# A change to a kernel

A Trainium2 kernel in raw Bass. Each change is traced through the code before it is run; then its result is given, and at the end why.

## The inputs

From the reference program:

~~~python
kernel_name = 'mk_macaron_d1_jaxref_r8_9a9d88'
~~~

The reference program's inputs, by name, type and shape:

~~~text
L0_attn_X: float32 [16, 256, 256]
L0_attn_Wq: float32 [256, 512]
L0_attn_Wk: float32 [256, 256]
L0_attn_Wv: float32 [256, 256]
L0_attn_Wo: float32 [512, 256]
L0_ffn_w_norm: float32 [256]
L0_ffn_w_router: float32 [256, 32]
L0_ffn_w_gate: float32 [32, 256, 176]
L0_ffn_w_up: float32 [32, 256, 176]
L0_ffn_w_down: float32 [32, 176, 256]
L0_ffn_sw_gate: float32 [256, 704]
L0_ffn_sw_up: float32 [256, 704]
L0_ffn_sw_down: float32 [704, 256]
L0_ffn_w_shared_gate: float32 [256, 1]
~~~

## The kernel

This version passes the check below. Parts that the changes do not touch are left out, as marked.

~~~python
from contextlib import ExitStack
import numpy as np
import concourse.bass as bass
from concourse import mybir
P = 128
F32 = mybir.dt.float32
F32R = mybir.dt.float32r
BF16 = mybir.dt.bfloat16
I32 = mybir.dt.int32
U32 = mybir.dt.uint32
ALU = mybir.AluOpType
ACT = mybir.ActivationFunctionType
AX = mybir.AxisListType
SEQS, SEQ, C = 16, 256, 256
T = SEQS * SEQ
KC = C // P
HEADS, KV_HEADS, HD = 16, 8, 32
REP = HEADS // KV_HEADS
E, TOPK, FE = 32, 4, 176
FS = 704
CAP = 128
LN_EPS, RMS_EPS = 1e-5, 1e-6
BLK = 512
NB = T // BLK
TJ = BLK // P
MT = 6
LAST = FS - 5 * P
GU = 2 * MT - 1
RW = E + 2
PAD = P
# ... lines 31 to 37 left out
HELD_X = 4
ZW = C + E
HELD_F = 3
TILES = T // P
# ... lines 42 to 44 left out
class Stage:
    def __init__(self, signals):
        self.signals = signals
# ... lines 48 to 54 left out
def split_matmul(nc, out, w_hi, w_lo, x_hi, x_lo, first, last):
    nc.tensor.matmul(out, w_hi, x_hi, start=first, stop=False)
    nc.tensor.matmul(out, w_lo, x_hi, start=False, stop=False)
    return nc.tensor.matmul(out, w_hi, x_lo, start=False, stop=last)
class SharedWeights:
    def __init__(self, nc, m, ins, sb, sem):
        self.ins, self.m, self.nc = ins, m, nc
        self.gate = sb("raw_gate", [P, KC, FS], F32)
        self.up = sb("raw_up", [P, KC, FS], F32)
        self.down = sb("raw_down", [P, MT, C], F32)
        self.gu_loaded = sem("raw_gu_loaded")
        self.down_loaded = sem("raw_down_loaded")
        self.hi_made = sem("shared_hi_made")
# ... lines 68 to 83 stand in the diff
        self.gu_total = len(self.gu_splits)
# ... lines 85 to 105 stand in the diff
        dve.wait_ge(self.down_hi_made, 1)
        for hi, lo, raw in self.down_splits:
            dve.tensor_tensor(lo, raw, hi.bitcast(F32), ALU.subtract).then_inc(self.lo_made, 1)
        dve.tensor_copy(self.m.down_lo[LAST:P, MT - 1, :], self.m.zeros[LAST:P, 0:C]).then_inc(self.lo_made, 1)
class AttentionWeights:
    def __init__(self, nc, m, ins, sb, sem):
        self.ins, self.m = ins, m
# ... lines 113 to 115 left out
        self.loaded = sem("attention_loaded")
        self.hi_made = sem("attention_hi_made")
        self.splits = []
    def list_splits(self):
        m = self.m
        for k in range(KC):
            for group in range(2):
                for r in range(REP):
                    q = self.q[:, k, :].rearrange("p (g j r d) -> p g r j d", g=2, r=REP, d=HD)[:, group, r]
                    n = REP * group + r
                    hi = m.qk_hi[:, k, n, :].rearrange("p (j d) -> p j d", d=HD)
                    lo = m.qk_lo[:, k, n, :].rearrange("p (j d) -> p j d", d=HD)
# ... lines 128 to 131 left out
    def load_tables(self, sp):
        self.n_loads = 2 + 4 * 4 + 3
        for dst, src in ((self.m.cos[:], self.ins["cos"]), (self.m.sin[:], self.ins["sin"])):
            sp.dma_start(dst, src).then_inc(self.loaded, 16)
    def load_projections(self, sp):
        for dst, name in ((self.q, "Wq"), (self.k, "Wk"), (self.v, "Wv")):
            sp.dma_start(dst[:], self.ins[name].rearrange("(k p) n -> p k n", p=P)).then_inc(self.loaded, 16)
        wo = self.ins["Wo"].rearrange("(g j r d) n -> g r j d n", g=2, r=REP, d=HD)
        for group in range(2):
            for r in range(REP):
                for j in range(4):
                    sp.dma_start(self.m.o[j * HD:(j + 1) * HD, REP * group + r, :], wo[group, r, j]
                                 ).then_inc(self.loaded, 16)
    def high_part(self, act, n):
        if n == 0:
            act.wait_ge(self.loaded, 16 * self.n_loads)
        hi, lo, raw = self.splits[n]
        act.copy(hi, raw).then_inc(self.hi_made, 1)
    def low_part(self, dve, n):
        hi, lo, raw = self.splits[n]
        dve.wait_ge(self.hi_made, n + 1)
        dve.tensor_tensor(lo, raw, hi.bitcast(F32), ALU.subtract)
class Front:
    def __init__(self, nc, m, src, sb, sem):
        self.m, self.src = m, src
# ... lines 157 to 162 left out
        self.half = sb("half", [P, HELD_F, TJ], F32)
# ... lines 164 to 176 left out
    def load(self, sp, b):
        q = b % HELD_F
        sp.dma_start(self.blocks[q], self.src[bass.ds(b * BLK, BLK), :].rearrange("(j p) c -> p j c", p=P)
                     ).then_inc(self.x_loaded[q], 16)
    def step(self, dve, ins, apart=False):
# ... lines 182 to 191 left out
    def statistics(self, dve, b):
        for j in range(TJ):
            ins = self.read(dve, b, j)
        self.variances(dve, b, ins)
    def variances(self, dve, b, ins):
        q = b % HELD_F
        self.step(dve, ins, apart=True)
# ... lines 199 to 202 left out
        self.step(dve, dve.tensor_scalar(var_in[:, q, 0, :], var, LN_EPS, None, ALU.add))
        self.step(dve, dve.reciprocal(var_in[:, q, 1, :], var_in[:, q, 0, :]))
        self.step(dve, dve.tensor_tensor(var_in[:, q, 1, :], var_in[:, q, 1, :], var, ALU.mult))
        dve.tensor_scalar(var_in[:, q, 1, :], var_in[:, q, 1, :], RMS_EPS, None, ALU.add).then_inc(self.vars_ready, 1)
    def scales(self, pool, b):
        q = b % HELD_F
        pool.wait_ge(self.vars_ready, b + 1)
        pool.tensor_tensor(self.rstd[:, q], self.var_in[:, q], self.m.neg_half[:], ALU.pow).then_inc(self.rstd_ready, 1)
        pool.tensor_scalar(self.back[:, q], self.moments[:, q, :, 0], -1.0, None, ALU.mult)
        pool.wait_ge(self.rstd_ready, b + 1)
        pool.tensor_tensor(self.z_scale[:, q], self.rstd[:, q, 0], self.rstd[:, q, 1], ALU.mult)
        pool.tensor_scalar(self.half[:, q], self.rstd[:, q, 0], 0.5, None, ALU.mult).then_inc(self.factors_ready, 1)
        pool.wait_ge(self.factors_ready, b + 1)
# ... lines 216 to 297 stand in the diff
        def sb(name, shape, dt, scope=ctx):
            return scope.enter_context(nc.sbuf_tensor(f"{name}_{tag}", shape, dt))
        def psum(name, shape):
            return ctx.enter_context(nc.psum_tensor(f"{name}_{tag}", shape, F32))
        signals = []
        begun = {}
        def sem(name, total=0):
            if name not in m.shared:
                m.shared[name] = (nc.alloc_semaphore(name=name), total)
                signals.append(m.shared[name][0])
                begun[signals[-1]] = 0
            else:
                begun[m.shared[name][0]] = m.shared[name][1]
            return m.shared[name][0]
        def reached(engine, signal, value):
            engine.wait_ge(signal, begun.get(signal, 0) + value)
# ... lines 314 to 318 left out
        LEAD = 18
# ... lines 320 to 328 left out
        gathered_rows = sb("rows", [P, HELD_ROWS, ZW], F32)
# ... lines 330 to 335 left out
        weights, attention_weights = None, None
        with ExitStack() as until_routed:
# ... lines 338 to 342 left out
            if attention_next:
                weights = SharedWeights(nc, m, ins, lambda name, shape, dt: sb(name, shape, dt, until_routed), sem)
# ... lines 345 to 357 left out
        base = sb("base", [P, HELD_X, TJ, C], F32)
# ... lines 359 to 378 left out
        silu = sb("silu", [P, 2, BLK], F32)
        act_gu = sb("act_gu", [P, 2, BLK], F32)
        a_hi = sb("a_hi", [P, MT, BLK], F32R)
# ... lines 382 to 389 stand in the diff
        base = [base[:, n] for n in range(HELD_X)] + [base_fourth[:]]
        back = [x[:, 0], x[:, 1], spare[:, 0], spare[:, 1]]
        zT = [psum(f"zT{k}", [P, BLK]) for k in range(KC)]
        small = psum("small", [P, BLK])
        logits = small[:, 0:TJ * RW].rearrange("p (j e) -> p j e", e=RW)
        upto = small[:, 256:256 + P]
# ... lines 396 to 426 left out
        gu_ready = sem("gu_ready", GU * NB)
        silu_ready = sem("silu_ready", MT * NB)
        prod_ready = sem("prod_ready", MT * NB)
        a_hi_ready = sem("a_hi_ready", MT * NB)
        a_lo_ready = sem("a_lo_ready", MT * NB)
# ... lines 432 to 465 left out
        def pieces_beside(e):
            first = LEAD + 2 * e + e // 2
# ... lines 468 to 488 left out
        def make_z(r, pieces=range(TJ)):
# ... lines 490 to 493 left out
            for j in pieces:
                nc.scalar.activation(z[:, q, j, :], front.blocks[h][:, j, :], ACT.Identity,
                                     bias=front.z_shift[:, h, j:j + 1],
                                     scale=front.z_scale[:, h, j:j + 1]).then_inc(z_ready, 1)
        def x_hi_parts(r):
# ... lines 499 to 501 left out
            for k in range(KC):
                reached(act, zT_ready, r * KC + k + 1)
                nc.scalar.activation(x_hi[h][:, k, :], zT[k][:], ACT.Copy, scale=m.w_norm[:, k:k + 1]).then_inc(hi_ready, 1)
        def x_lo_parts(r):
            for k in range(KC):
                reached(dve, hi_ready, r * KC + k + 1)
                dve.scalar_tensor_tensor(out=x_lo[held(r)][:, k, :], in0=zT[k][:], scalar=m.w_norm[:, k:k + 1],
                                         in1=x_hi[held(r)][:, k, :].bitcast(F32), op0=ALU.mult,
                                         op1=ALU.subtract).then_inc(lo_ready, 1)
        def input_split(pe):
            reached(pe, lo_ready, KC)
        def on_sync(sp, before, following):
# ... lines 514 to 521 left out
            def store_z(r):
                reached(sp, z_ready, TJ * (r + 1))
                sp.dma_start(block_rows(m.z_rows, r)[:, :, 0:C], z[:, r % 2]).then_inc(z_stored[r % 2], 16)
            def store_probs(r):
                reached(sp, probs_ready, r + 1)
                sp.dma_start(block_rows(m.z_rows, r)[:, :, C:ZW], probs[:, r % 2]).then_inc(probs_stored[r % 2], 16)
            def store_base(r):
                reached(sp, base_ready, TJ * (r + 1))
                sp.dma_start(block_rows(acc, r), base[held(r)]).then_inc(base_stored, 16)
            def store_out(b):
# ... lines 532 to 535 left out
                sp.dma_start(block_rows(acc, b), base[held(b)]).then_inc(out_stored[held(b)], 16)
# ... lines 537 to 550 left out
            def load_gate_up(e):
                for half, name in enumerate(("w_gate", "w_up")):
                    sp.dma_start(w_gu[:, e % HELD_W, half, :, :], ins[name][e].rearrange("(p k) f -> p k f", k=KC)
                                 ).then_inc(w_gu_loaded[e % HELD_W], 16)
            def load_down(e):
                sp.dma_start(w_down[:, e % HELD_W, :, :], ins["w_down"][e].rearrange("(p k) n -> p k n", k=2)
                             ).then_inc(w_down_loaded[e % HELD_W], 16)
            def slot(b, f, r, s):
# ... lines 559 to 568 left out
                store_counts(r)
                if r == NB - 1:
                    load_ranks()
                if s is not None and s + 1 < NB:
# ... lines 573 to 579 stand in the diff
            if before:
                before.wait_stored(sp)
            if attention_weights:
                attention_weights.load_tables(sp)
# ... lines 584 to 590 left out
            for e in range(HELD_W):
                load_gate_up(e)
                load_down(e)
            for e in range(HELD_W, E):
# ... lines 595 to 597 left out
                load_down(e)
# ... lines 599 to 617 left out
        def on_gpsimd(pool, before, following):
            def make_base(r):
                q = r % HELD_F
                reached(pool, front.scales_ready, r + 1)
                if MERGED <= r < NB - 1:
                    reached(pool, out_stored[held(r)], 16)
                for j in range(TJ):
                    pool.tensor_scalar(base[held(r)][:, j, :], front.blocks[q][:, j, :], front.base_scale[:, q, j:j + 1],
                                       front.base_shift[:, q, j:j + 1], ALU.mult, ALU.add).then_inc(base_ready, 1)
            def gather(e):
# ... lines 628 to 630 left out
                pool.indirect_dma_start(
                    out=gathered_rows[:, n, :], out_offset=None, in_=m.z_rows,
                    in_offset=bass.IndirectOffsetOnAxis(ap=slots[:, e:e + 1], axis=0),
                    bounds_check=last_row, oob_is_err=False).then_inc(gathered[n], 16)
            def add(e):
                at_least(pool, added, 16 * e)
                reached(pool, y_scaled, e + 1)
                pool.indirect_dma_start(
                    out=acc, out_offset=bass.IndirectOffsetOnAxis(ap=slots[:, e:e + 1], axis=0),
# ... lines 640 to 645 stand in the diff
                make_base(0)
                make_base(1)
                make_base(2)
            else:
                make_base(0)
                front.scales(pool, 1)
                make_base(1)
                weights.high_down(pool)
                front.scales(pool, 2)
                make_base(2)
            for r in range(3, NB - 2):
                front.scales(pool, r)
                make_base(r)
            for r in range(NB - 2, NB):
                front.scales(pool, r)
            for r in range(NB - 2, NB):
                make_base(r)
            for q in range(2):
                reached(pool, z_stored[q], 16 * (NB // 2))
# ... lines 665 to 670 stand in the diff
            for e in range(E):
                add(e)
                if e + HELD_ROWS < E:
                    gather(e + HELD_ROWS)
        def on_tensor(pe, before, following):
            def turn_logits(r):
                reached(pe, lT_taken, r + 1)
                at_least(pe, counted, r)
                for j in range(TJ):
                    last = nc.tensor.transpose(logits[:, j, :], logitsT[0:RW, j * P:(j + 1) * P], m.ident[0:RW, 0:RW])
                last.then_inc(logits_ready, 1)
            def count(r):
                reached(pe, chosen_ready, r + 1)
                for j in range(TJ):
                    at = slice(j * E, (j + 1) * E)
                    for k in range(TOPK):
                        last = nc.tensor.matmul(upto[at, :], chosen[:, j * TOPK + k, :], m.upto[:], start=k == 0,
                                                stop=k == TOPK - 1)
                last.then_inc(pos_ready, 1)
            def tile_starts():
                reached(pe, counted, NB)
                reached(pe, rank_loaded, 16 * 4)
                nc.tensor.matmul(starts, m.earlier[:], rank[:, :, P - 1], start=True, stop=True).then_inc(starts_ready, 1)
            def find(r):
                reached(pe, in_tile_ready, 1)
                at_least(pe, lists_ready, r if r > 4 else r - 1)
                for n in range(4):
                    g, e = divmod(r * 4 + n, E8)
                    at = slice(g * TILES, (g + 1) * TILES)
                    last = nc.tensor.matmul(listed(r)[:, n, :], in_tile[at, e, :], rank[at, e, :], start=True, stop=True)
                last.then_inc(listed_ready, 1)
# ... lines 702 to 708 stand in the diff
                    elif (c - behind) % 2 == 0:
                        reached(pe, silu_ready, b * MT + (c - behind) // 2 + 1)
                    else:
                        reached(pe, prod_ready, b * MT + (c - behind) // 2 + 1)
                last = split_matmul(nc, gu_bank(b, c)[:], m.gu_hi[:, k, c, :], m.gu_lo[:, k, c, :],
# ... lines 714 to 716 left out
            def down_proj(b, j, mts):
                bank = down_bank(b, j)
                if mts[0] == 0:
# ... lines 720 to 725 left out
                    if weights and b == 0 and j == 0:
                        reached(pe, weights.lo_made, weights.total)
                at = slice(j * P, (j + 1) * P)
# ... lines 729 to 831 left out
            def turn_products(e):
                reached(pe, prod_done, e + 1)
                reached(pe, xT_copied, min(e + 2, E))
                for k in range(2):
                    last = nc.tensor.transpose(prodT_ps[:, k, :], prod[:, e % 2, k:FE:2], m.ident[:])
# ... lines 837 to 844 left out
                for k in range(2):
                    last = nc.tensor.matmul(y_ps, prodT[:, e % 2, k, :], w_down[:, n, k, :], start=k == 0, stop=k == 1)
                last.then_inc(y_ready, 1)
# ... lines 848 to 854 stand in the diff
                slot(b, *ROUTES[b])
            lead()
            turn_rows(0)
# ... lines 858 to 873 left out
        def on_scalar(act, before, following):
            def take_logits(r):
                reached(act, lT_ready, r + 1)
                at_least(act, logits_ready, r)
                nc.scalar.copy(logitsT[0:RW, :], zT[0][0:RW, :]).then_inc(lT_taken, 1)
            def exponentials(r):
# ... lines 880 to 884 left out
                nc.scalar.activation(warm[:], m.w_norm[:, 0:1], ACT.Silu).then_inc(warmed, 1)
            def silu_of(b, mt):
# ... lines 887 to 891 left out
                else:
                    nc.scalar.activation(silu[LAST:P, mt % 2, :], bank[0:LAST, :], ACT.Silu).then_inc(silu_ready, 1)
            def a_hi_part(b, mt):
# ... lines 895 to 897 left out
                nc.scalar.copy(a_hi[rows_, mt, :], act_gu[rows_, mt % 2, :]).then_inc(a_hi_ready, 1)
# ... lines 899 to 949 left out
            def followup(p):
                if p < LAST_PIECE:
                    b, i = piece_of(p)
                    if i < GU * HALVES and i % 4 == 1:
# ... lines 954 to 965 left out
                at_least(act, added, 16 * (e - HELD_Y + 1))
                nc.scalar.activation(y[:, e % HELD_Y, :], y_ps, ACT.Copy,
                                     scale=gathered_rows[:, e % HELD_ROWS, C + e:C + e + 1]).then_inc(y_scaled, 1)
# ... lines 969 to 978 stand in the diff
            for b in range(1, MERGED):
                slot(b, *ROUTES[b])
            for p in range(0, LEAD):
# ... lines 982 to 994 left out
        def on_vector(dve, before, following):
            def step(ins_, apart=False):
                front.step(dve, ins_, apart)
            def statistics(r):
                if r < NB:
                    front.statistics(dve, r)
# ... lines 1001 to 1031 left out
            def take_counts(r):
                reached(dve, pos_ready, r + 1)
                at_least(dve, counts_stored[r % 2], 16 * (r // 2))
                dve.tensor_copy(counts[:, r % 2, :], upto).then_inc(counted, 1)
# ... lines 1036 to 1046 left out
            def list_tiles():
# ... lines 1048 to 1050 left out
                dve.tensor_copy(rank[:, :, P - 1], m.tile_f[:].to_broadcast([P, E8])).then_inc(in_tile_ready, 1)
            def list_experts(r):
# ... lines 1053 to 1062 left out
                dve.scalar_tensor_tensor(out=slots[:, r * 4:(r + 1) * 4], in0=token[:, s], scalar=-float(P),
                                         in1=local[:, s], op0=ALU.add, op1=ALU.add).then_inc(lists_ready, 1)
# ... lines 1065 to 1075 left out
            def a_lo_part(b, mt):
                reached(dve, a_hi_ready, b * MT + mt + 1)
                if mt < MT - 1:
                    dve.tensor_tensor(a_lo[:, mt, :], act_gu[:, mt % 2, :], a_hi[:, mt, :].bitcast(F32),
                                      ALU.subtract).then_inc(a_lo_ready, 1)
                else:
                    dve.tensor_tensor(a_hi[LAST:P, mt, :], act_gu[0:LAST, mt % 2, :], a_hi[0:LAST, mt, :].bitcast(F32),
                                      ALU.subtract).then_inc(a_lo_ready, 1)
            def outputs(b, half):
# ... lines 1085 to 1092 left out
                for j in (2 * half, 2 * half + 1):
                    if b < MERGED or b == NB - 1:
                        under = base[h] if b < MERGED else back[b - MERGED]
                        dve.scalar_tensor_tensor(out=base[h][:, j, :], in0=down_bank(b, j), scalar=half_gate[:, b, j:j + 1],
                                                 in1=under[:, j, :], op0=ALU.mult, op1=ALU.add).then_inc(out_ready, 1)
# ... lines 1098 to 1100 left out
            def combine(b):
                reached(dve, reloaded[b - MERGED], 16)
                dve.tensor_tensor(base[held(b)], base[held(b)], back[b - MERGED], ALU.add).then_inc(combined, 1)
# ... lines 1104 to 1182 left out
            def followup(p):
# ... lines 1184 to 1188 left out
                if 1 <= p <= LAST_PIECE:
# ... lines 1190 to 1197 left out
                    for half in range(2):
                        if i == ends[half]:
                            outputs(b, half)
            def copy_rows(e):
                reached(dve, xT_ready, e + 1)
                at_least(dve, gu_done, e - 1)
                for k in range(KC):
                    last = dve.tensor_scalar(xT[:, e % 2, k, :], xT_ps[:, k, :], m.w_norm_pairs[:, k:k + 1], None,
# ... lines 1206 to 1212 left out
                reached(dve, prodT_ready, e + 1)
                at_least(dve, y_ready, e - 1)
                dve.tensor_copy(prodT[:, e % 2], prodT_ps).then_inc(prodT_copied, 1)
# ... lines 1216 to 1225 stand in the diff
            lead()
            copy_rows(0)
            for e in range(E):
                if e + 1 < E:
                    copy_rows(e + 1)
                first, *middle, last_piece = pieces_beside(e)
                followup(first)
# ... lines 1233 to 1253 left out
        stage.on_sync, stage.on_gpsimd, stage.on_tensor = on_sync, on_gpsimd, on_tensor
        stage.on_scalar, stage.on_vector = on_scalar, on_vector
        stage.two_banks_taken, stage.all_banks_taken = two_banks_taken, all_banks_taken
        stage.turn, stage.make_z, stage.x_hi_parts, stage.x_lo_parts = turn, make_z, x_hi_parts, x_lo_parts
        stage.front, stage.input_split = front, input_split
        return stage
def attention(nc, m, src, dst, before):
    ctx = ExitStack()
    with ctx:
        def sb(name, shape, dt):
            return ctx.enter_context(nc.sbuf_tensor(f"{name}_at", shape, dt))
        def psum(name, shape):
            return ctx.enter_context(nc.psum_tensor(f"{name}_at", shape, F32))
        signals = []
        def sem(name):
            signals.append(nc.alloc_semaphore(name=f"{name}_at"))
            return signals[-1]
        QT = SEQ // P
# ... lines 1272 to 1274 left out
        JH = 4
# ... lines 1276 to 1350 left out
        sp, pe, act, pool, dve = nc.sync, nc.tensor, nc.scalar, nc.gpsimd, nc.vector
        def load_norm(sp, b):
            q = b % HELD
            at_least(sp, stored[q], 16 * (b // HELD))
            sp.dma_start(xn[:, q], seq_rows(src, b)).then_inc(xn_loaded[q], 16)
# ... lines 1356 to 1366 left out
        def project(b, q, n, halves=(0, 1)):
# ... lines 1368 to 1373 left out
            for c in halves:
                for k in range(KC):
# ... lines 1376 to 1379 left out
                    else:
                        at = slice(c * P, (c + 1) * P)
# ... lines 1382 to 1412 left out
        def denominators(b, g):
            pe.wait_ge(summed, b * GROUPS + g + 1)
            at_least(pe, den_taken, b * GROUPS + g)
            for of_both in (False, True):
                for j in range(JH):
                    if of_both:
                        weights = both[:, g, j]
                    else:
                        weights = probs[:, QT * g, j].rearrange("p (r s) -> p r s", r=REP)[:, :, 0:P]
                    at = slice(of_both * P, (of_both + 1) * P)
# ... lines 1423 to 1425 left out
        def output(b):
# ... lines 1427 to 1429 left out
            for t in range(QT):
                for g in range(GROUPS):
                    if t == 0 and g == 1:
                        pe.wait_ge(y_lo_ready, b * GROUPS + GROUPS)
                    for r in range(REP):
                        at = slice(r * SEQ + t * P, r * SEQ + (t + 1) * P)
# ... lines 1436 to 1439 left out
        def tensor_slot(b, q, behind=True, ahead=True, further=True, following=None):
# ... lines 1441 to 1478 left out
        def aT_hi_part(b):
            act.wait_ge(aT_ready, b + 1)
            at_least(act, piece_ready, 4 * b)
            nc.scalar.copy(aT_hi[:], pj[0][:]).then_inc(aT_hi_ready, 1)
        def copy_v(b, q):
            act.wait_ge(piece_ready, 4 * b + 4)
            at_least(act, pv_done, UNITS * (b - 1))
            nc.scalar.copy(v[:, q], pj[PIECE_BANK[3]][:]).then_inc(v_copied, 1)
# ... lines 1487 to 1498 left out
        def take_values(b, g, engine=act, copy=nc.scalar.copy):
# ... lines 1500 to 1503 left out
            copy(pv_sb[:, g, :], pv[:]).then_inc(taken, 1)
        def y_hi_part(b, g, engine=act, copy=nc.scalar.copy):
            engine.wait_ge(y_ready, b * GROUPS + g + 1)
            at_least(engine, out_ready, b)
            copy(y_hi[:, g, :], y[:, g, :]).then_inc(y_hi_ready, 1)
        def scalar_slot(b, q, held, behind=True, ahead=True, further=True, following=None):
# ... lines 1510 to 1535 left out
        def root(b):
            pool.wait_ge(var_ready, b + 1)
            at_least(pool, a_ready, b)
            pool.tensor_tensor(rstd[:], var_in[:], m.neg_half[:, 0, 0:QT], ALU.pow).then_inc(rstd_ready, 1)
# ... lines 1540 to 1547 left out
        def rope_sum(b, q, n):
            c = 2 * ((n - 1) % PIECES)
            pool.wait_ge(sin_done, b * PIECES + n + 1)
            pool.tensor_tensor(roped[:, q, c:c + 2, :], by_cos[:, n], by_sin[:, n], ALU.add).then_inc(roped_ready, 1)
        def causal(b, u):
# ... lines 1553 to 1555 left out
            pool.affine_select(out=diag, in_=diag, compare_op=ALU.is_ge, fill=m.zero_reg, base=0,
                               pattern=[[0, JH], [0, REP], [1, P]], channel_multiplier=-1).then_inc(probs_ready, 1)
# ... lines 1558 to 1585 left out
        def statistics(b):
            q = b % HELD
            at_least(dve, shift_ready, b)
            dve.wait_ge(xn_loaded[q], 16 * (b // HELD + 1))
            for t in range(QT):
                ins = dve.bn_stats(stats[:, t, :], xn[:, q, t, :])
            ins.then_inc(stat, 1)
            wait_apart(dve, stat, b * 2 + 1, marks)
            for t in range(QT):
                ins = dve.bn_aggr(moments[:, t, :], stats[:, t, :])
            ins.then_inc(stat, 1)
            dve.wait_ge(stat, b * 2 + 2)
            dve.tensor_scalar(var_in[:], moments[:, :, 1], LN_EPS, None, ALU.add).then_inc(var_ready, 1)
# ... lines 1599 to 1608 left out
        def add_tiles(b, g):
# ... lines 1610 to 1613 left out
            first = probs[:, QT * g].rearrange("p j (r s) -> p j r s", r=REP)[:, :, :, P:SEQ]
# ... lines 1615 to 1635 left out
        def vector_slot(b, following=None):
            behind, further = b > 0, b + 2 < SEQS
# ... lines 1638 to 1754 left out
        def on_sync(sp, before, following):
            for b in range(SEQS):
                if b == SEQS - 4:
                    sp.wait_ge(o_lo_ready, 1)
                    for n in range(4):
                        sp.wait_ge(stored[n], 16)
                    for n in range(4, HELD):
                        sp.wait_ge(stored[n], 32)
                    for n in range(HELD_F):
                        following.front.load(sp, n)
                store(b)
                if b + HELD < SEQS:
                    load_norm(sp, b + HELD)
        def on_tensor(pe, before, following):
            before.two_banks_taken(pe)
            tensor_slot(0, 0, behind=False)
            with pe.Fori(0, SEQS // 2 - 2) as i:
                for q in range(2):
                    tensor_slot(i * 2 + (q + 1), 1 - q)
            tensor_slot(SEQS - 3, 1)
            tensor_slot(SEQS - 2, 0, further=False)
            tensor_slot(SEQS - 1, 1, ahead=False, further=False, following=following)
        def on_scalar(act, before, following):
            scalar_slot(0, 0, 2, behind=False)
            nc.scalar.copy(o_hi[:], m.o[:]).then_inc(o_hi_ready, 1)
            with act.Fori(0, (SEQS - 4) // HELD) as i:
                for n in range(1, HELD + 1):
                    scalar_slot(i * HELD + n, n % 2, (n + 2) % HELD)
            scalar_slot(SEQS - 3, 1, (SEQS - 1) % HELD)
            scalar_slot(SEQS - 2, 0, 0, further=False, following=following)
            scalar_slot(SEQS - 1, 1, 0, ahead=False, further=False, following=following)
        def on_gpsimd(pool, before, following):
            m.zero_reg = pool.to_reg(0.0)
            root(0)
            root(1)
            for n in range(PIECES):
                rope_sin(0, n)
                rope_sum(0, 0, n)
            gpsimd_slot(0, 0)
            with pool.Fori(0, SEQS // 2 - 2) as i:
                for q in range(2):
                    gpsimd_slot(i * 2 + (q + 1), 1 - q)
            gpsimd_slot(SEQS - 3, 1)
            gpsimd_slot(SEQS - 2, 0, further=False, following=following)
            gpsimd_last_slot(following)
        def on_vector(dve, before, following):
            vector_slot(0)
            dve.wait_ge(o_hi_ready, 1)
            dve.tensor_tensor(o_lo[:], m.o[:], o_hi[:].bitcast(F32), ALU.subtract).then_inc(o_lo_ready, 1)
            for b in range(1, SEQS - 3):
                vector_slot(b)
            for b in range(SEQS - 3, SEQS - 1):
                vector_slot(b, following)
            vector_last_slot(following)
# ... lines 1809 to 1817 left out
        stage.on_sync, stage.on_gpsimd, stage.on_tensor = on_sync, on_gpsimd, on_tensor
        stage.on_scalar, stage.on_vector = on_scalar, on_vector
        return stage
def build(nc, ins, out):
    m = Memory()
    ctx = ExitStack()
    with ctx:
        def sb(name, shape, dt):
            return ctx.enter_context(nc.sbuf_tensor(name, shape, dt))
        m.gu_hi = sb("gu_hi", [P, KC, GU, P], F32R)
        m.gu_lo = sb("gu_lo", [P, KC, GU, P], F32R)
        m.down_hi = sb("down_hi", [P, MT, C], F32R)
        m.down_lo = sb("down_lo", [P, MT, C], F32R)
        m.router_hi = sb("router_hi", [P, KC, P], F32R)
        m.router_lo = sb("router_lo", [P, KC, P], F32R)
# ... lines 1833 to 1837 left out
        m.w_norm = sb("w_norm", [P, KC], F32)
        m.w_norm_pairs = sb("w_norm_pairs", [P, KC], F32)
        m.zeros = sb("zeros", [P, ZW], F32)
        m.cos = sb("cos", [P, SEQ], F32)
        m.sin = sb("sin", [P, SEQ], F32)
        m.ident = sb("ident", [P, P], F32)
        m.upto = sb("upto", [P, P], BF16)
        m.earlier = sb("earlier", [P, P], BF16)
        m.slot_f = sb("slot_f", [P, P], F32)
        m.part_f = sb("part_f", [P, 1], F32)
        m.pad_f = sb("pad_f", [P, 1], F32)
        m.tile_f = sb("tile_f", [P, 1], F32)
        m.ones_f = sb("ones_f", [P, HD], F32)
        m.neg_half = sb("neg_half", [P, 2, TJ], F32)
        m.iota_e = sb("iota_e", [P, E], F32)
        m.z_rows = nc.dram_tensor("z_rows", [T + PAD, ZW], F32, kind="Internal").ap()
        m.counts = nc.dram_tensor("counts", [TILES, E, P], BF16, kind="Internal").ap()
        m.acc1 = nc.dram_tensor("acc1", [T + PAD, C], F32, kind="Internal").ap()
        m.x2 = nc.dram_tensor("x2", [T, C], F32, kind="Internal").ap()
        m.acc2 = out
        m.shared = {}
        def run(*stages):
            in_order = list(zip(stages, (None, *stages), (*stages[1:], None)))
            with nc.Block() as block:
                @block.sync
                def _(sp):
                    for stage, before, following in in_order:
                        stage.on_sync(sp, before, following)
                @block.gpsimd
                def _(pool):
                    for stage, before, following in in_order:
                        stage.on_gpsimd(pool, before, following)
                @block.tensor
                def _(pe):
                    for stage, before, following in in_order:
                        stage.on_tensor(pe, before, following)
                @block.scalar
                def _(act):
                    for stage, before, following in in_order:
                        stage.on_scalar(act, before, following)
                @block.vector
                def _(dve):
                    for stage, before, following in in_order:
                        stage.on_vector(dve, before, following)
        def tools(stack, signals, tag):
            def sem(name):
                signals.append(nc.alloc_semaphore(name=f"{name}_{tag}"))
                return signals[-1]
            return lambda name, shape, dt: stack.enter_context(nc.sbuf_tensor(f"{name}_{tag}", shape, dt)), sem
        fronts = Stage([])
        with ExitStack() as first:
            front = Front(nc, m, ins["X"], *tools(first, fronts.signals, "f1"))
            ffn_before = ffn(nc, m, "1", m.acc1, front, ins, attention_next=True)
        with ExitStack() as second:
            front = Front(nc, m, m.x2, *tools(second, fronts.signals, "f2"))
# ... lines 1893 to 1908 left out
def kernel(**inputs):
# ... lines 1910 to 1915 left out
    ins = {name: nc.dram_tensor(f"in_{name}", a.shape, mybir.dt.from_np(a.dtype), kind="ExternalInput").ap()
# ... lines 1917 to 1921 left out
~~~

## The check

Each version is built for the chip and then run in the instruction-level simulator with its race detector on. The run must end, and the outputs must be finite and agree with the reference within bounds. A version can fail by a data race, a semaphore race, a deadlock, NaN or inf, wrong values, a read of memory that it has not written, or a refusal by the build. The simulator fills memory that was never written with NaN and refuses most reads of bytes that still belong to an earlier tile.

## Change 1, to the kernel above

~~~diff
--- before.py
+++ after.py
@@ -68,16 +68,12 @@
         self.down_hi_made = sem("shared_down_hi_made")
         self.lo_made = sem("shared_lo_made")
         self.gu_splits, self.down_splits = [], []
-        g, u = self.gate[:], self.up[:]
-        for c in range(GU):
-            mt = c // 2
-            if mt < MT - 1:
-                src = (g, u)[c % 2][:, :, mt * P:(mt + 1) * P]
-                self.gu_splits.append((m.gu_hi[:, :, c, :], m.gu_lo[:, :, c, :], src))
-            else:
-                for half, src in enumerate((g, u)):
-                    at = slice(half * LAST, (half + 1) * LAST)
-                    self.gu_splits.append((m.gu_hi[:, :, c, at], m.gu_lo[:, :, c, at], src[:, :, mt * P:FS]))
+        for half, raw in enumerate((self.gate[:], self.up[:])):
+            for mt in range(MT - 1):
+                c = 2 * mt + half
+                self.gu_splits.append((m.gu_hi[:, :, c, :], m.gu_lo[:, :, c, :], raw[:, :, mt * P:(mt + 1) * P]))
+            at = slice(half * LAST, (half + 1) * LAST)
+            self.gu_splits.append((m.gu_hi[:, :, GU - 1, at], m.gu_lo[:, :, GU - 1, at], raw[:, :, (MT - 1) * P:FS]))
         self.down_splits.append((m.down_hi[:, 0:MT - 1, :], m.down_lo[:, 0:MT - 1, :], self.down[:, 0:MT - 1, :]))
         self.down_splits.append((m.down_hi[0:LAST, MT - 1, :], m.down_lo[0:LAST, MT - 1, :],
                                  self.down[0:LAST, MT - 1, :]))
@@ -85,21 +81,23 @@
         self.total = self.gu_total + len(self.down_splits) + 1
     def load_gate(self, sp):
         sp.dma_start(self.gate[:], self.ins["sw_gate"].rearrange("(k p) f -> p k f", p=P)).then_inc(self.gu_loaded, 16)
-    def load_rest(self, sp):
+    def load_up(self, sp):
         sp.dma_start(self.up[:], self.ins["sw_up"].rearrange("(k p) f -> p k f", p=P)).then_inc(self.gu_loaded, 16)
+    def load_down(self, sp):
         sp.dma_start(self.down[:, 0:MT - 1, :], self.ins["sw_down"][0:(MT - 1) * P, :].rearrange("(c p) n -> p c n", p=P)
                      ).then_inc(self.down_loaded, 16)
         for at in (slice(0, LAST), slice(LAST, P)):
             sp.dma_start(self.down[at, MT - 1, :], self.ins["sw_down"][(MT - 1) * P:FS, :]).then_inc(self.down_loaded, 16)
-    def high_gate_up(self, act):
-        act.wait_ge(self.gu_loaded, 32)
-        for hi, lo, raw in self.gu_splits:
+    def high_gate_up(self, act, first, behind):
+        act.wait_ge(self.gu_loaded, 16 if behind <= MT else 32)
+        for hi, lo, raw in self.gu_splits[first:behind]:
             act.copy(hi, raw).then_inc(self.hi_made, 1)
     def high_down(self, pool):
         pool.wait_ge(self.down_loaded, 48)
         pool.tensor_copy(self.m.down_hi[:], self.down[:]).then_inc(self.down_hi_made, 1)
-    def low_gate_up(self, dve):
-        for n, (hi, lo, raw) in enumerate(self.gu_splits):
+    def low_gate_up(self, dve, first, behind):
+        for n in range(first, behind):
+            hi, lo, raw = self.gu_splits[n]
             dve.wait_ge(self.hi_made, n + 1)
             dve.tensor_tensor(lo, raw, hi.bitcast(F32), ALU.subtract).then_inc(self.lo_made, 1)
     def low_down(self, dve):
@@ -216,82 +214,85 @@
         pool.tensor_tensor(self.z_shift[:, q], self.back[:, q], self.z_scale[:, q], ALU.mult)
         pool.tensor_tensor(self.base_shift[:, q], self.back[:, q], self.half[:, q], ALU.mult)
         pool.tensor_scalar(self.base_scale[:, q], self.half[:, q], 1.0, None, ALU.add).then_inc(self.scales_ready, 1)
-def setup(nc, m, ins, front, weights, scratch):
-    ctx = ExitStack()
-    with ctx:
-        def sem(name):
-            return ctx.enter_context(nc.semaphore(name))
-        raw_router = scratch[:, 0, 0:KC * P].rearrange("p (k n) -> p k n", k=KC)
-        zeros = m.zeros
-        whole = scratch[:, 1, :].bitcast(I32)
-        iota_i, slot_i = whole[:, 0:E], whole[:, P:2 * P]
-        part_i, tile_i = whole[:, 2 * P:2 * P + 1], whole[:, 3 * P:3 * P + 1]
-        tile_made = sem("tile_made")
-        loaded = sem("setup_loaded")
-        made = sem("setup_made")
-        cleared = sem("setup_cleared")
-        hi_made = sem("setup_hi_made")
-        with nc.Block() as block:
-            @block.sync
-            def _(sp):
-                sp.wait_ge(made, 1)
-                sp.dma_start(raw_router[:, :, 0:E], ins["w_router"].rearrange("(k p) n -> p k n", p=P)).then_inc(loaded, 16)
-                sp.dma_start(raw_router[:, :, E:E + 1], ins["w_sgate"].rearrange("(k p) n -> p k n", p=P),
-                             allow_slow_non_contiguous=True).then_inc(loaded, 16)
-                for k in range(KC):
-                    sp.dma_start(m.w_norm[:, k:k + 1], ins["w_norm"][k * P:(k + 1) * P].rearrange("(p a) -> p a", a=1),
-                                 allow_slow_non_contiguous=True).then_inc(loaded, 16)
-                sp.dma_start(m.w_norm_pairs[:], ins["w_norm"].rearrange("(p k) -> p k", k=KC)).then_inc(loaded, 16)
-                front.load(sp, 0)
-                weights.load_gate(sp)
-                front.load(sp, 1)
-                weights.load_rest(sp)
-                sp.wait_ge(made, 2)
-                for rows in (m.z_rows, m.acc1, m.acc2):
-                    sp.dma_start(rows[T:T + PAD, :], zeros[:, 0:rows.shape[1]]).then_inc(cleared, 16)
-                sp.wait_ge(cleared, 3 * 16)
-                sp.wait_ge(loaded, (3 + KC) * 16)
-            @block.gpsimd
-            def _(pool):
-                pool.memset(raw_router, 0.0).then_inc(made, 1)
-                pool.memset(zeros[:], 0.0).then_inc(made, 1)
-                pool.iota(iota_i, [[1, E]], base=0, channel_multiplier=0).then_inc(made, 1)
-                pool.iota(slot_i, [[1, P]], base=0, channel_multiplier=0).then_inc(made, 1)
-                pool.iota(part_i, [[0, 1]], base=0, channel_multiplier=1).then_inc(made, 1)
-                pool.memset(m.ident[:], 0.0).then_inc(made, 1)
-                pool.memset(m.upto[:], 1.0).then_inc(made, 1)
-                pool.memset(m.earlier[:], 0.0).then_inc(made, 1)
-                pool.memset(m.neg_half[:], -0.5).then_inc(made, 1)
-                pool.memset(m.ones_f[:], 1.0).then_inc(made, 1)
-                pool.wait_ge(made, 10)
-                for g in range(4):
-                    at = slice(g * TILES, (g + 1) * TILES)
-                    pool.memset(m.earlier[at, at], 1.0).then_inc(made, 1)
-                pool.wait_ge(made, 14)
-                pool.affine_select(out=m.ident[:], in_=m.ident[:], compare_op=ALU.not_equal, fill=1.0, base=0,
-                                   pattern=[[-1, P]], channel_multiplier=1)
-                pool.affine_select(out=m.upto[:], in_=m.upto[:], compare_op=ALU.is_ge, fill=0.0, base=0,
-                                   pattern=[[1, P]], channel_multiplier=-1)
-                pool.affine_select(out=m.earlier[:], in_=m.earlier[:], compare_op=ALU.is_gt, fill=0.0, base=0,
-                                   pattern=[[1, P]], channel_multiplier=-1)
-                front.scales(pool, 0)
-            @block.scalar
-            def _(act):
-                act.wait_ge(loaded, (3 + KC) * 16)
-                act.copy(m.router_hi[:], raw_router).then_inc(hi_made, 1)
-            @block.vector
-            def _(dve):
-                dve.wait_ge(made, 5)
-                dve.tensor_copy(m.iota_e[:], iota_i)
-                dve.tensor_copy(m.slot_f[:], slot_i)
-                dve.tensor_copy(m.part_f[:], part_i)
-                dve.tensor_scalar(m.pad_f[:], part_i, T + 1.0, None, ALU.add)
-                dve.tensor_scalar(tile_i, part_i, TILES - 1, None, ALU.bitwise_and).then_inc(tile_made, 1)
-                dve.wait_ge(tile_made, 1)
-                dve.tensor_scalar(m.tile_f[:], tile_i, 1.0, None, ALU.add)
-                dve.wait_ge(hi_made, 1)
-                dve.tensor_tensor(m.router_lo[:], raw_router, m.router_hi[:].bitcast(F32), ALU.subtract)
-                front.statistics(dve, 0)
+def setup(nc, m, ins, front, weights, scratch, sem):
+    raw_router = scratch[:, 0, 0:KC * P].rearrange("p (k n) -> p k n", k=KC)
+    zeros = m.zeros
+    whole = scratch[:, 1, :].bitcast(I32)
+    iota_i, slot_i = whole[:, 0:E], whole[:, P:2 * P]
+    part_i, tile_i = whole[:, 2 * P:2 * P + 1], whole[:, 3 * P:3 * P + 1]
+    tile_made = sem("tile_made")
+    loaded = sem("setup_loaded")
+    made = sem("setup_made")
+    cleared = sem("setup_cleared")
+    hi_made = sem("setup_hi_made")
+    constants = sem("constants")
+    router_made = sem("router_made")
+    def on_sync(sp):
+        sp.wait_ge(made, 1)
+        sp.dma_start(raw_router[:, :, 0:E], ins["w_router"].rearrange("(k p) n -> p k n", p=P)).then_inc(loaded, 16)
+        sp.dma_start(raw_router[:, :, E:E + 1], ins["w_sgate"].rearrange("(k p) n -> p k n", p=P),
+                     allow_slow_non_contiguous=True).then_inc(loaded, 16)
+        for k in range(KC):
+            sp.dma_start(m.w_norm[:, k:k + 1], ins["w_norm"][k * P:(k + 1) * P].rearrange("(p a) -> p a", a=1),
+                         allow_slow_non_contiguous=True).then_inc(loaded, 16)
+        sp.dma_start(m.w_norm_pairs[:], ins["w_norm"].rearrange("(p k) -> p k", k=KC)).then_inc(loaded, 16)
+        front.load(sp, 0)
+        weights.load_gate(sp)
+        front.load(sp, 1)
+        weights.load_up(sp)
+        weights.load_down(sp)
+        sp.wait_ge(made, 2)
+        for rows in (m.z_rows, m.acc1, m.acc2):
+            sp.dma_start(rows[T:T + PAD, :], zeros[:, 0:rows.shape[1]]).then_inc(cleared, 16)
+    def on_gpsimd(pool):
+        pool.memset(raw_router, 0.0).then_inc(made, 1)
+        pool.memset(zeros[:], 0.0).then_inc(made, 1)
+        pool.iota(iota_i, [[1, E]], base=0, channel_multiplier=0).then_inc(made, 1)
+        pool.iota(slot_i, [[1, P]], base=0, channel_multiplier=0).then_inc(made, 1)
+        pool.iota(part_i, [[0, 1]], base=0, channel_multiplier=1).then_inc(made, 1)
+        pool.memset(m.ident[:], 0.0).then_inc(made, 1)
+        pool.memset(m.upto[:], 1.0).then_inc(made, 1)
+        pool.memset(m.earlier[:], 0.0).then_inc(made, 1)
+        pool.memset(m.neg_half[:], -0.5).then_inc(made, 1)
+        pool.memset(m.ones_f[:], 1.0).then_inc(made, 1)
+        pool.wait_ge(made, 10)
+        for g in range(4):
+            at = slice(g * TILES, (g + 1) * TILES)
+            pool.memset(m.earlier[at, at], 1.0).then_inc(made, 1)
+        pool.wait_ge(made, 14)
+        pool.affine_select(out=m.ident[:], in_=m.ident[:], compare_op=ALU.not_equal, fill=1.0, base=0,
+                           pattern=[[-1, P]], channel_multiplier=1).then_inc(constants, 1)
+        pool.affine_select(out=m.upto[:], in_=m.upto[:], compare_op=ALU.is_ge, fill=0.0, base=0,
+                           pattern=[[1, P]], channel_multiplier=-1).then_inc(constants, 1)
+        pool.affine_select(out=m.earlier[:], in_=m.earlier[:], compare_op=ALU.is_gt, fill=0.0, base=0,
+                           pattern=[[1, P]], channel_multiplier=-1).then_inc(constants, 1)
+        front.scales(pool, 0)
+    def on_scalar(act):
+        act.wait_ge(loaded, (3 + KC) * 16)
+        act.copy(m.router_hi[:], raw_router).then_inc(hi_made, 1)
+    def on_vector(dve):
+        dve.wait_ge(made, 5)
+        dve.tensor_copy(m.iota_e[:], iota_i)
+        dve.tensor_copy(m.slot_f[:], slot_i)
+        dve.tensor_copy(m.part_f[:], part_i)
+        dve.tensor_scalar(m.pad_f[:], part_i, T + 1.0, None, ALU.add)
+        dve.tensor_scalar(tile_i, part_i, TILES - 1, None, ALU.bitwise_and).then_inc(tile_made, 1)
+        dve.wait_ge(tile_made, 1)
+        dve.tensor_scalar(m.tile_f[:], tile_i, 1.0, None, ALU.add)
+        dve.wait_ge(hi_made, 1)
+        dve.tensor_tensor(m.router_lo[:], raw_router, m.router_hi[:].bitcast(F32), ALU.subtract).then_inc(router_made, 1)
+        front.statistics(dve, 0)
+    def on_tensor(pe):
+        pe.wait_ge(constants, 3)
+    def router_split(pe):
+        pe.wait_ge(router_made, 1)
+    def rows_cleared(pool):
+        pool.wait_ge(cleared, 3 * 16)
+    begin = Stage([])
+    begin.on_sync, begin.on_gpsimd, begin.on_tensor = on_sync, on_gpsimd, on_tensor
+    begin.on_scalar, begin.on_vector = on_scalar, on_vector
+    begin.router_split, begin.rows_cleared = router_split, rows_cleared
+    return begin
 def ffn(nc, m, tag, acc, front, ins, attention_next=False):
     ctx = ExitStack()
     with ctx:
@@ -382,8 +383,7 @@
         a_lo = sb("a_lo", [P, MT - 1, BLK], F32R)
         rank = sb("rank", [P, E8, P], BF16)
         absent = sb("absent", [P, 2, 4], F32)
-        if attention_next:
-            setup(nc, m, ins, front, weights, act_gu)
+        begin = setup(nc, m, ins, front, weights, act_gu, sem) if attention_next else None
         spare = w_gu[:].rearrange("p n a k f -> p (n a k f)")[:, 0:2 * TJ * C].rearrange("p (q j c) -> p q j c", q=2, j=TJ)
         x_hi = [x_hi[:, n] for n in range(HELD_X - 1)] + [x_hi_third[:], x_hi_fourth[:]]
         x_lo = [x_lo[:, n] for n in range(HELD_X - 1)] + [x_lo_third[:], x_lo_fourth[:]]
@@ -573,7 +573,8 @@
                     store_z(s + 1)
                 store_probs(r)
                 store_out(b)
-            if not before:
+            if begin:
+                begin.on_sync(sp)
                 load_x(2)
             store_z(0)
             store_z(1)
@@ -640,6 +641,8 @@
                     in_=y[:, e % HELD_Y, :], in_offset=None, compute_op=ALU.add,
                     bounds_check=last_row, oob_is_err=True).then_inc(added, 16)
             last_row = pool.to_reg(T + PAD - 1)
+            if begin:
+                begin.on_gpsimd(pool)
             if before:
                 front.scales(pool, 2)
                 before.last_output(pool)
@@ -665,6 +668,8 @@
                 reached(pool, probs_stored[q], 16 * (NB // 2))
             for b in range(MERGED):
                 reached(pool, out_stored[held(b)], 16)
+            if begin:
+                begin.rows_cleared(pool)
             for e in range(HELD_ROWS):
                 gather(e)
             reached(pool, base_stored, 16 * (NB - MERGED))
@@ -702,7 +707,7 @@
             def gate_up(b, c, k):
                 if k == 0:
                     if weights and b == 0:
-                        reached(pe, weights.lo_made, c + 1 if c < GU - 1 else weights.gu_total)
+                        reached(pe, weights.lo_made, MT + c // 2 + 1)
                     behind = 3 if b < MERGED else 2
                     if c < behind:
                         at_least(pe, prod_ready, MT * b)
@@ -848,7 +853,9 @@
             if before:
                 slot_behind(*ROUTES[0])
             else:
+                begin.on_tensor(pe)
                 turn(0)
+                begin.router_split(pe)
                 router(0)
                 slot(0, *ROUTES[0])
             for b in range(1, MERGED):
@@ -969,10 +976,12 @@
             if before:
                 slot_behind(*ROUTES[0])
             else:
+                begin.on_scalar(act)
+                weights.high_gate_up(act, 0, MT)
                 make_z(0)
+                weights.high_gate_up(act, MT, MT + 3)
                 x_hi_parts(0)
-                if weights:
-                    weights.high_gate_up(act)
+                weights.high_gate_up(act, MT + 3, 2 * MT)
                 take_logits(0)
                 make_z(1)
                 slot(0, *ROUTES[0])
@@ -1216,10 +1225,12 @@
             if before:
                 slot_behind(*ROUTES[0])
             else:
+                begin.on_vector(dve)
+                weights.low_gate_up(dve, 0, MT)
                 statistics(1)
+                weights.low_gate_up(dve, MT, MT + 3)
                 x_lo_parts(0)
-                if weights:
-                    weights.low_gate_up(dve)
+                weights.low_gate_up(dve, MT + 3, 2 * MT)
                 slot(0, *ROUTES[0])
             for b in range(1, MERGED):
                 slot(b, *ROUTES[b])
~~~

### Trace

1. The hunks, in order.
 - Split list: `gu_splits` reordered from per-chunk to gate first, then up; touches `m.gu_hi`, `m.gu_lo`, raw `gate` and `up`.
 - `load_rest` becomes `load_up` and `load_down`; `high_gate_up` and `low_gate_up` take a range. The wait on `gu_loaded` becomes 16 or 32.
 - `setup` loses its own `nc.Block`, becomes per-engine functions, takes its semaphores from `sem`, and adds `constants` and `router_made`. The waits on `cleared` and `loaded` at the end of the sync block go; `cleared` moves to `rows_cleared`.
 - `ffn`: `begin = setup(...)`, with `act_gu` still the scratch.
 - Sync, gpsimd, tensor, scalar and vector queues call `begin`'s functions; gpsimd waits on `cleared` before the gathers.
 - `gate_up`: wait on `lo_made` becomes `MT + c // 2 + 1`.
 - Scalar and vector: the splits are done in three ranges, 0..6, 6..9, 9..12.

2. Split order against the new PE wait. `KC = 2`, `MT = 6`, `GU = 11`. For half 0 the list holds c = 0, 2, 4, 6, 8 at indices 0 to 4 and the gate tail at 5; for half 1 it holds c = 1, 3, 5, 7, 9 at 6 to 10 and the up tail at 11. Does `MT + c // 2 + 1` cover each chunk? For c = 0 it is 7, past index 0. For c = 1 it is 7, so index 6 is done. For c = 5 it is 9, so index 8 (c = 5) is done. For c = 9 it is 11, so index 10 is done. For c = 10 it is 12, so both tails, 5 and 11, are done. Every value is right, and `hi` precedes its `lo` through `hi_made`. The total stays 12 + 2 + 1 = 15.

3. Ranges. Scalar makes 0..6, 6..9, 9..12, and vector takes the same ranges, each `low` waiting for `hi_made` n + 1 with n counted over the whole list. Scalar increments once per split in list order. Counts agree.

4. `constants`. Pool waits `made` 10, makes four memsets, waits 14, then three `affine_select` calls each carry `.then_inc(constants, 1)`. PE does `pe.wait_ge(constants, 3)` before `turn(0)`. `m.ident`, `m.upto` and `m.earlier` are therefore complete before PE uses them. `m.neg_half` is read by Pool in `front.scales(pool, 0)`, after `pool.wait_ge(made, 14)`. This closes.

5. Router weights. `raw_router` is cleared by Pool (`made` 1), then written by DMA after `sp.wait_ge(made, 1)`. Scalar waits `loaded` at (3 + 2) * 16 = 80. The DMAs on `loaded` are the router, the gate column, two `w_norm` columns and `w_norm_pairs`: five, so 80 is the full total. PE waits `router_made` 1 before `router(0)`; that follows vector's wait on `hi_made`, so both `router_hi` and `router_lo` stand written.

6. Scratch reuse without the closing barrier. Can `act_gu` be overwritten while `raw_router` or the iota columns are still read? The writer of the products is in left-out lines. A product of this stage needs gate and up matmuls, and those wait for `lo_made` at 7 or more. Vector increments `lo_made` only after its `router_lo` subtract and the iota reads, which stand earlier on the same strict FIFO queue; vector's `dve.wait_ge(hi_made, 1)` also covers scalar's read. The chain orders the reuse.

7. Other data formerly behind the barrier. `m.w_norm` is read by scalar after its own wait for 80; vector reads it in `x_lo_parts` after `hi_ready`, which scalar raises later. `m.zeros` is read by `low_down` on vector, which waited `made` 5 and so passed the second memset. The pad rows of `z_rows`, `acc1` and `acc2` are written by three DMAs on `cleared`, and Pool waits 48 before the first gather and first add. The vector constants `iota_e`, `slot_f`, `part_f` and `pad_f` precede `tile_i`, whose `tile_made` is waited for; `tile_f` precedes the later waits in `front.statistics`. Their users are partly left out; nothing printed shows a consumer on another queue ahead of them.

8. Could the queues form a cycle? Pool sits in `front.scales(pool, 0)` for vector's `vars_ready`. Vector needs scalar's router copy, which needs the SP loads, which need only `made` 1. Scalar then does range 0..6 and `make_z(0)`, which needs Pool's scales. PE needs `z_ready` for `turn(0)`, and scalar's `x_hi_parts(0)` needs `zT_ready`. Vector's ranges need only earlier scalar work. Every edge points backward, so no cycle shows.

9. The partial wait on `gu_loaded`. The writers are `sp.dma_start(self.gate[:], ...).then_inc(self.gu_loaded, 16)` and `sp.dma_start(self.up[:], ...).then_inc(self.gu_loaded, 16)`. Scalar waits `act.wait_ge(self.gu_loaded, 16 if behind <= MT else 32)`. The first call is `high_gate_up(act, 0, MT)`, so `behind` = 6 and the wait is for 16. The old wait was 32, the total of both DMAs. Does anything keep the second DMA from adding to the count before the first has landed?

10. The order in the new `on_sync` is `weights.load_gate(sp)`, `front.load(sp, 1)`, `weights.load_up(sp)`. `front.load` is a plain `dma_start` on `x_loaded[1]`. SP waits for nothing between the gate and up loads; its next wait is `sp.wait_ge(made, 2)`, after the down loads. Both weight DMAs can be in flight together on one semaphore. Scalar's only earlier wait is `loaded` 80, which concerns DMAs issued before the gate load and does not hold back the up load.

11. Can both fill the 16? The Trainium skill's DMA page states that each participating engine posts its own +1 (on HWDGE the sequencer writes the remainder at once), that completion is not FIFO per issuing engine, and that two DMAs sharing one semaphore can satisfy the earlier wait by mixed increments. For instance, 12 from gate plus 4 from up make 16 while four of gate's engines have not landed. Scalar would then copy unfinished parts of `gate` into `m.gu_hi`. SP's issue order does not remove this.

12. Does another line repair the order? Vector's `low_gate_up(dve, 0, MT)` waits only for `hi_made`, which the same scalar copies raise. The wait for 32 comes with range 6..9, after the gate copies are issued. Nothing orders the up increments after scalar's wait for 16. Elsewhere the printed code gives separate semaphores to overlapping transfers (`x_loaded[q]`, `z_stored[r % 2]`) or waits for a full total, as at 80 and 48; `added` is serialised by Pool's own `at_least(pool, added, 16 * e)`. The wait for 16 has neither protection.

13. Weighing. The removed barrier is replaced by waits that cover the visible uses, and the index arithmetic of the split agrees. The fault that remains is the wait on `gu_loaded` at 16, which increments of two different DMAs can meet. It stands in program order on every schedule, early in the kernel, before any output exists. An unordered read of `gate` is its consequence; in a lucky timing the values would even be right, so wrong numbers are less sure than the semaphore finding. The forecast is a failure by a semaphore race on `gu_loaded`.

Verdict before the run: it fails with a semaphore race (chance of passing: 7 in 100).

### Result

The version failed with a semaphore race.

~~~text
SemaphoreRace: Activation (I-7054) waits for semaphore $109 raw_gu_loaded >= 16, which can be met by SP (I-59) (incremented it to 16) and also by SP (I-61) (incremented it to 32): on hardware the wait may pass after either.
~~~

## Trying a fix

Step 11 found this fault. Semaphore $109 is `raw_gu_loaded`; the waiter, Activation I-7054, is the wait for 16 in `high_gate_up(act, 0, MT)`. SP I-59 and I-61, whose listed totals are 16 and 32, are the gate and up loads.

~~~diff
--- before.py
+++ after.py
@@ -64,4 +64,5 @@
         self.down = sb("raw_down", [P, MT, C], F32)
         self.gu_loaded = sem("raw_gu_loaded")
+        self.up_loaded = sem("raw_up_loaded")
         self.down_loaded = sem("raw_down_loaded")
         self.hi_made = sem("shared_hi_made")
@@ -83,5 +84,5 @@
         sp.dma_start(self.gate[:], self.ins["sw_gate"].rearrange("(k p) f -> p k f", p=P)).then_inc(self.gu_loaded, 16)
     def load_up(self, sp):
-        sp.dma_start(self.up[:], self.ins["sw_up"].rearrange("(k p) f -> p k f", p=P)).then_inc(self.gu_loaded, 16)
+        sp.dma_start(self.up[:], self.ins["sw_up"].rearrange("(k p) f -> p k f", p=P)).then_inc(self.up_loaded, 16)
     def load_down(self, sp):
         sp.dma_start(self.down[:, 0:MT - 1, :], self.ins["sw_down"][0:(MT - 1) * P, :].rearrange("(c p) n -> p c n", p=P)
@@ -90,5 +91,7 @@
             sp.dma_start(self.down[at, MT - 1, :], self.ins["sw_down"][(MT - 1) * P:FS, :]).then_inc(self.down_loaded, 16)
     def high_gate_up(self, act, first, behind):
-        act.wait_ge(self.gu_loaded, 16 if behind <= MT else 32)
+        act.wait_ge(self.gu_loaded, 16)
+        if behind > MT:
+            act.wait_ge(self.up_loaded, 16)
         for hi, lo, raw in self.gu_splits[first:behind]:
             act.copy(hi, raw).then_inc(self.hi_made, 1)
~~~

Each weight load now has its own semaphore, and 16 is the full total of each, so no increment of the up load can meet the gate wait. Ranges ending at 9 and 12 also wait for the up load, while early gate splits remain possible. One more semaphore is allocated, likely within the 256 on the core, of which some are reserved. The main risk is a hidden fault from the removed closing barrier, in a left-out reader of the setup constants or the scratch. Chance of passing: 85 in 100.

The patched version passed the check.

The run confirms that a separate semaphore per weight load removes the race, and it showed no second fault; the patched version was not run on a chip. The patch cures the fault: gate splits still start after 16 on `gu_loaded`, and later ranges also wait for 16 on `up_loaded`. It gives up none of the change's overlap and costs one semaphore. That this fits was a guess at left-out lines, which the passing build bears out.

## Why change 1 failed

The rule is on the Trainium skill's DMA page: up to 16 engines finish independently and each counts for itself, so a later DMA's early completions can fill an earlier one's count; it asks for one semaphore per in-flight slot. Before the change the wait was for 32, the full total of both loads, which no partial mixture can reach. The page reports such stale reads measured on trn2 in a test program; this kernel on a chip: not run.

The trace in hindsight. Steps 9 to 12 decided it, and they hold. Recounted: five DMAs on `loaded` make 80, three on `cleared` make 48, and `MT + c // 2 + 1` gives 7 for c = 0 and 1, 9 for c = 5, 11 for c = 9 and 12 for c = 10, each covering its splits. Steps 6 and 8 lean partly on left-out lines (the writer of `act_gu`, the wait in `turn(0)`), and step 7 says so for its constants. The patched version keeps the split order, the removal of the barrier and the other new waits, so in the simulator those doubts close; that settles nothing about a chip.

To carry over. When a wait counts fewer increments than the DMAs on its semaphore will make, check each increment that it does not count. It is safe if it is ordered after the wait, or after the increments that the wait counts. If it is ordered after neither, give the DMAs separate semaphores, order the later DMA after the wait or after the earlier DMA's completion, or wait for the full total.
